# Fusing the expert-gate scores and the row transpose of the second normalised activations into one matrix product, with the row buffers, PSUM use and scatter schedule adjusted

A Trainium2 kernel in Tile, reviewed for correctness before it was run.

## The reference

~~~python
import numpy as np
import jax
import jax.numpy as jnp
def _softmax(x, axis=-1):
    return jax.nn.softmax(x, axis=axis)
def _gelu(x):
    return jax.nn.gelu(x, approximate=True)
def _silu(x):
    return jax.nn.silu(x)
def _sigmoid(x):
    return jax.nn.sigmoid(x)
def _layernorm(x, axis=-1, eps=1e-05):
    m = jnp.mean(x, axis=axis, keepdims=True)
    v = jnp.var(x, axis=axis, keepdims=True)
    return (x - m) / jnp.sqrt(v + eps)
def _scatter_add(tgt, idx, src, axis=0):
    return tgt.at[idx].add(src)
def _segment_sum(src, seg, n):
    return jax.ops.segment_sum(src, seg, n)
kernel_name = 'mk_adaln_d1_jaxref_r8_e8062f'
def setup_inputs(seed: int=0):
    np.random.seed(seed)
    _w = jnp.asarray
    def _L0_attn_setup():
        import jax, jax.numpy as jnp
        import numpy as np
        H = 16
        W = 32
        D_MODEL = 128
        D_FF = 512
        EPS = 1e-05
        def _layernorm(x, g, b):
            mu = jnp.mean(x, axis=-1, keepdims=True)
            var = jnp.mean(jnp.square(x - mu), axis=-1, keepdims=True)
            return (x - mu) * jax.lax.rsqrt(var + EPS) * g + b
        def _sliding_attn(q, k, v, w):
            B, Hh, S, d = q.shape
            nc = S // w
            qc = q.reshape(B, Hh, nc, w, d)
            kp = jnp.pad(k, ((0, 0), (0, 0), (w, w), (0, 0)))
            vp = jnp.pad(v, ((0, 0), (0, 0), (w, w), (0, 0)))
            idx = (jnp.arange(nc) * w)[:, None] + jnp.arange(3 * w)[None, :]
            kc = kp[:, :, idx, :]
            vc = vp[:, :, idx, :]
            scores = jnp.einsum('bhcqd,bhckd->bhcqk', qc, kc)
            q_pos = jnp.arange(nc)[:, None, None] * w + jnp.arange(w)[None, :, None]
            k_pos = jnp.arange(nc)[:, None, None] * w - w + jnp.arange(3 * w)[None, None, :]
            rel = k_pos - q_pos
            valid = (jnp.abs(rel) <= w) & (k_pos >= 0) & (k_pos < S)
            scores = jnp.where(valid[None, None], scores, jnp.float32(-1000000000.0))
            p = jax.nn.softmax(scores, axis=-1)
            out = jnp.einsum('bhcqk,bhckd->bhcqd', p, vc)
            return out.reshape(B, Hh, S, d)
        key = jax.random.key(seed)
        ks = jax.random.split(key, 8)
        B, S = (2, 512)
        src = jax.random.normal(ks[0], (B, S, D_MODEL), dtype=jnp.float32)
        ln1_g = jnp.ones((D_MODEL,), jnp.float32)
        ln1_b = jnp.zeros((D_MODEL,), jnp.float32)
        ln2_g = jnp.ones((D_MODEL,), jnp.float32)
        ln2_b = jnp.zeros((D_MODEL,), jnp.float32)
        W1 = jax.random.normal(ks[1], (D_MODEL, D_FF), jnp.float32) * 0.02
        b1 = jnp.zeros((D_FF,), jnp.float32)
        W2 = jax.random.normal(ks[2], (D_FF, D_MODEL), jnp.float32) * 0.02
        b2 = jnp.zeros((D_MODEL,), jnp.float32)
        return {'src': src, 'ln1_g': ln1_g, 'ln1_b': ln1_b, 'ln2_g': ln2_g, 'ln2_b': ln2_b, 'W1': W1, 'b1': b1, 'W2': W2, 'b2': b2}
    _L0_attn_in = _L0_attn_setup()
    def _L0_ffn_setup():
        import jax, jax.numpy as jnp
        import numpy as np
        TOP_K = 2
        def _ffn(x, w1, b1, w2, b2):
            h = jax.nn.gelu(x @ w1.T + b1, approximate=False)
            return h @ w2.T + b2
        key = jax.random.key(seed)
        ks = jax.random.split(key, 10)
        D, F, E = (128, 512, 8)
        s = 0.02
        return {'x': jax.random.normal(ks[0], (2, 512, D), dtype=jnp.float32), 'gate_w': jax.random.normal(ks[1], (E, D), dtype=jnp.float32) * s, 'w1': jax.random.normal(ks[2], (E, F, D), dtype=jnp.float32) * s, 'b1': jax.random.normal(ks[3], (E, F), dtype=jnp.float32) * s, 'w2': jax.random.normal(ks[4], (E, D, F), dtype=jnp.float32) * s, 'b2': jax.random.normal(ks[5], (E, D), dtype=jnp.float32) * s, 'sw1': jax.random.normal(ks[6], (F, D), dtype=jnp.float32) * s, 'sb1': jax.random.normal(ks[7], (F,), dtype=jnp.float32) * s, 'sw2': jax.random.normal(ks[8], (D, F), dtype=jnp.float32) * s, 'sb2': jax.random.normal(ks[9], (D,), dtype=jnp.float32) * s}
    _L0_ffn_in = _L0_ffn_setup()
    _L0_c = _w((lambda *s: np.random.randn(*s).astype(np.float32) * 0.05)(4, 128))
    _L0_wmod = _w((lambda *s: np.random.randn(*s).astype(np.float32) * 0.05)(128, 6 * 128) * 128 ** (-0.5))
    _d = {'L0_attn_src': _L0_attn_in['src'], 'L0_attn_ln1_g': _L0_attn_in['ln1_g'], 'L0_attn_ln1_b': _L0_attn_in['ln1_b'], 'L0_attn_ln2_g': _L0_attn_in['ln2_g'], 'L0_attn_ln2_b': _L0_attn_in['ln2_b'], 'L0_attn_W1': _L0_attn_in['W1'], 'L0_attn_b1': _L0_attn_in['b1'], 'L0_attn_W2': _L0_attn_in['W2'], 'L0_attn_b2': _L0_attn_in['b2'], 'L0_ffn_gate_w': _L0_ffn_in['gate_w'], 'L0_ffn_w1': _L0_ffn_in['w1'], 'L0_ffn_b1': _L0_ffn_in['b1'], 'L0_ffn_w2': _L0_ffn_in['w2'], 'L0_ffn_b2': _L0_ffn_in['b2'], 'L0_ffn_sw1': _L0_ffn_in['sw1'], 'L0_ffn_sb1': _L0_ffn_in['sb1'], 'L0_ffn_sw2': _L0_ffn_in['sw2'], 'L0_ffn_sb2': _L0_ffn_in['sb2'], 'L0_c': _L0_c, 'L0_wmod': _L0_wmod}
    _x0 = _d['L0_attn_src']
    _d['L0_attn_src'] = jax.random.normal(jax.random.fold_in(jax.random.key(seed), 1), (4, 1024, 128), dtype=_x0.dtype)
    del _x0
    return _d
def reference(L0_attn_src, L0_attn_ln1_g, L0_attn_ln1_b, L0_attn_ln2_g, L0_attn_ln2_b, L0_attn_W1, L0_attn_b1, L0_attn_W2, L0_attn_b2, L0_ffn_gate_w, L0_ffn_w1, L0_ffn_b1, L0_ffn_w2, L0_ffn_b2, L0_ffn_sw1, L0_ffn_sb1, L0_ffn_sw2, L0_ffn_sb2, L0_c, L0_wmod):
    def _L0_attn_ref(src, ln1_g, ln1_b, ln2_g, ln2_b, W1, b1, W2, b2):
        import jax, jax.numpy as jnp
        import numpy as np
        H = 16
        W = 32
        D_MODEL = 128
        D_FF = 512
        EPS = 1e-05
        def _layernorm(x, g, b):
            mu = jnp.mean(x, axis=-1, keepdims=True)
            var = jnp.mean(jnp.square(x - mu), axis=-1, keepdims=True)
            return (x - mu) * jax.lax.rsqrt(var + EPS) * g + b
        def _sliding_attn(q, k, v, w):
            B, Hh, S, d = q.shape
            nc = S // w
            qc = q.reshape(B, Hh, nc, w, d)
            kp = jnp.pad(k, ((0, 0), (0, 0), (w, w), (0, 0)))
            vp = jnp.pad(v, ((0, 0), (0, 0), (w, w), (0, 0)))
            idx = (jnp.arange(nc) * w)[:, None] + jnp.arange(3 * w)[None, :]
            kc = kp[:, :, idx, :]
            vc = vp[:, :, idx, :]
            scores = jnp.einsum('bhcqd,bhckd->bhcqk', qc, kc)
            q_pos = jnp.arange(nc)[:, None, None] * w + jnp.arange(w)[None, :, None]
            k_pos = jnp.arange(nc)[:, None, None] * w - w + jnp.arange(3 * w)[None, None, :]
            rel = k_pos - q_pos
            valid = (jnp.abs(rel) <= w) & (k_pos >= 0) & (k_pos < S)
            scores = jnp.where(valid[None, None], scores, jnp.float32(-1000000000.0))
            p = jax.nn.softmax(scores, axis=-1)
            out = jnp.einsum('bhcqk,bhckd->bhcqd', p, vc)
            return out.reshape(B, Hh, S, d)
        B, S, _ = src.shape
        d_head = D_MODEL // H
        qkv = src.reshape(B, S, H, d_head).transpose(0, 2, 1, 3)
        attn = _sliding_attn(qkv, qkv, qkv, W)
        attn = attn.transpose(0, 2, 1, 3).reshape(B, S, D_MODEL)
        x = _layernorm(src + attn, ln1_g, ln1_b)
        ff = jnp.maximum(x @ W1 + b1, 0.0) @ W2 + b2
        return _layernorm(x + ff, ln2_g, ln2_b)
    def _L0_ffn_ref(x, gate_w, w1, b1, w2, b2, sw1, sb1, sw2, sb2):
        import jax, jax.numpy as jnp
        import numpy as np
        TOP_K = 2
        def _ffn(x, w1, b1, w2, b2):
            h = jax.nn.gelu(x @ w1.T + b1, approximate=False)
            return h @ w2.T + b2
        B, S, D = x.shape
        E = gate_w.shape[0]
        xt = x.reshape(-1, D)
        scores = jax.nn.softmax(xt @ gate_w.T, axis=-1)
        topk_w, topk_idx = jax.lax.top_k(scores, TOP_K)
        out = jnp.zeros_like(xt)
        for e in range(E):
            we = jnp.sum(jnp.where(topk_idx == e, topk_w, 0.0), axis=-1)
            out = out + we[:, None] * _ffn(xt, w1[e], b1[e], w2[e], b2[e])
        out = out + _ffn(xt, sw1, sb1, sw2, sb2)
        return out.reshape(B, S, D)
    x = L0_attn_src
    mod = (_silu(L0_c) @ L0_wmod).reshape(L0_c.shape[0], 6, 1, -1)
    sa, ca, ga, sb, cb, gb = (mod[:, 0], mod[:, 1], mod[:, 2], mod[:, 3], mod[:, 4], mod[:, 5])
    ga = (2 * (ga >= 0) - 1) * jnp.maximum(jnp.abs(ga), 0.25)
    gb = (2 * (gb >= 0) - 1) * jnp.maximum(jnp.abs(gb), 0.25)
    h = _layernorm(x, axis=-1) * (1 + ca) + sa
    x = x + ga * _L0_attn_ref(h, L0_attn_ln1_g, L0_attn_ln1_b, L0_attn_ln2_g, L0_attn_ln2_b, L0_attn_W1, L0_attn_b1, L0_attn_W2, L0_attn_b2)
    h = _layernorm(x, axis=-1) * (1 + cb) + sb
    x = x + gb * _L0_ffn_ref(h, L0_ffn_gate_w, L0_ffn_w1, L0_ffn_b1, L0_ffn_w2, L0_ffn_b2, L0_ffn_sw1, L0_ffn_sb1, L0_ffn_sw2, L0_ffn_sb2)
    return x
_drawn_inputs = setup_inputs
def setup_inputs(seed=0):
    import zlib
    import numpy as np
    out = dict(_drawn_inputs(seed))
    spreads = {'L0_attn_ln1_g': (1.0, 0.2),
     'L0_attn_ln1_b': (0.0, 0.322),
     'L0_attn_ln2_g': (1.0, 0.2),
     'L0_attn_ln2_b': (0.0, 0.288),
     'L0_attn_b1': (0.0, 0.8),
     'L0_attn_b2': (0.0, 0.3)}
    factors = {'L0_attn_W1': 3.68,
     'L0_attn_W2': 2.909,
     'L0_ffn_gate_w': 8.0,
     'L0_ffn_w1': 8.0,
     'L0_ffn_b1': 8.0,
     'L0_ffn_w2': 8.0,
     'L0_ffn_b2': 22.552,
     'L0_ffn_sw1': 4.408,
     'L0_ffn_sb1': 8.0,
     'L0_ffn_sw2': 4.303,
     'L0_ffn_sb2': 8.0}
    for name, (base, spread) in spreads.items():
        noise = np.random.default_rng([zlib.crc32(name.encode()), seed]).standard_normal(out[name].shape)
        drawn = base * np.exp(spread * noise) if base else spread * noise
        out[name] = jnp.asarray(drawn.astype(out[name].dtype))
    for name, factor in factors.items():
        out[name] = (out[name] * factor).astype(out[name].dtype)
    return out
~~~

## The kernel before

This version passed the check below.

Parts that the change does not touch are left out, as marked.

~~~python
from contextlib import ExitStack
import concourse.bass as bass
import concourse.tile as tile
from concourse import mybir
from concourse._compat import with_exitstack
from concourse.masks import make_identity
F32 = mybir.dt.float32
BF16 = mybir.dt.bfloat16
I32 = mybir.dt.int32
AF = mybir.ActivationFunctionType
ALU = mybir.AluOpType
AX = mybir.AxisListType
P = 128
D = 128
B, S = 4, 1024
H, DH = 16, 8
W = 32
QT_N = 64
F = 512
NF = F // P
E = 8
BT = 4
GR = 256
SOON = 5
NSOON = (2 * 512 * SOON - E * (GR - 1)) // GR
REST = 2 * 4096 - NSOON * GR
NBIG = (REST // P - E) // 2
NSMALL = REST // P + E - 1 - 2 * NBIG
NLATE = NBIG + NSMALL
NG = NSOON + NLATE
LIST = 4096 + GR
ROWS = E * LIST + E * GR
WROW = F + NF * D + NF
TPB = S // P
NT = B * TPB
NBLK = NT // BT
LATE = NBLK - 3
EPS = 1e-5
MASKED = -1e9
# ... lines 40 to 58 left out
):
    nc = tc.nc
    cp = ctx.enter_context(tc.tile_pool(name="const", bufs=1))
    def const(name, shape, dtype=F32):
        return cp.tile(shape, dtype, tag=name, name=name)
    one = ctx.enter_context(tc.tile_pool(name="one", bufs=1))
    two = ctx.enter_context(tc.tile_pool(name="two", bufs=2))
    small = ctx.enter_context(tc.tile_pool(name="small", bufs=3))
# ... lines 67 to 69 left out
    def load_x(b, half):
        t0 = b * TPB + half * BT
        nc.sync.dma_start(xr[:, t0 : t0 + BT, :], x_v[b][:, half * BT : (half + 1) * BT, :])
    load_x(0, 0)
    ct = two.tile([P, B], F32, tag="yg", name="ct", bufs=3)
    nc.sync.dma_start(ct, c_t)
    wm = two.tile([P, 6 * D], F32, tag="ex", name="wm", bufs=3)
# ... lines 77 to 83 left out
    psb = ctx.enter_context(tc.tile_pool(name="psb", bufs=3, space=bass.MemoryType.PSUM))
    pss = ctx.enter_context(tc.tile_pool(name="pss", bufs=1, space=bass.MemoryType.PSUM))
    shared_bank = ctx.enter_context(tc.tile_pool(name="psq", bufs=1, space=bass.MemoryType.PSUM)).tile(
# ... lines 87 to 94 left out
    def bank(name, shape=None):
        return pss.tile(shape or [P, 512], F32, tag="bank", name=name)
    def bcast(v, n=BT):
        return v.unsqueeze(1).to_broadcast([P, n, D])
    ones_p = const("ones_p", [P, P], BF16)
    tri_p = const("tri_p", [P, P], BF16)
    nc.vector.memset(ones_p, 1.0)
    def warm(n):
        for k in range(n):
            nc.tensor.matmul(
                shared_bank, lhsT=ones_p, rhs=ones_p.unsqueeze(1).to_broadcast([P, BT, P]),
                start=True, stop=True,
            )
    warm(14)
    ident = const("ident", [P, P])
    make_identity(nc, ident)
    sc = const("sc", [P, B])
    nc.scalar.activation(sc, ct, AF.Silu)
    scb = one.tile([P, BT * P], F32, tag="x1t", name="scb").rearrange("p (b q) -> p b q", q=P)
    nc.vector.tensor_copy(scb, sc.unsqueeze(2).to_broadcast([P, B, P]))
    nhalf = const("nhalf", [P, BT])
    nc.gpsimd.memset(nhalf, -0.5)
    identb = const("identb", [P, P], BF16)
    nc.vector.tensor_copy(identb, ident)
    blk = const("blk", [P, 4])
    nc.vector.tensor_reduce(
        blk, ident.rearrange("p (g j d) -> p j g d", j=4, d=DH), AX.XY, ALU.max
    )
    SUB, PARTS, SPAN = 16, 3, 3 * W
    RQ = SUB + PARTS
# ... lines 125 to 142 left out
    DV = DH + 1
# ... lines 144 to 149 left out
    hot = two.tile([P, SUB], F32, tag="yg", name="hot", bufs=3)
    nc.vector.tensor_reduce(hot, ident.rearrange("p (b r) -> p r b", r=SUB), AX.X, ALU.max)
    h2t = const("h2t", [P, NT * P])
    SETS = 8
    lists = tc.dram_tile([ROWS, D + 2], F32, name="lists")
# ... lines 155 to 157 left out
    blanks = [
        two.tile([P, SETS, D + 2], F32, tag="wg", name=f"blank{k}", bufs=4) for k in range(3)
# ... lines 160 to 164 left out
    def make_lists():
# ... lines 166 to 170 left out
        nc.gpsimd.iota(
            list_of, pattern=[[LIST, E]], base=0, channel_multiplier=0,
            allow_small_or_imprecise_dtypes=True,
        )
        nc.gpsimd.iota(
            place_of, pattern=[[2 * BT * P, NBLK], [1, BT]], base=0, channel_multiplier=2 * BT,
            allow_small_or_imprecise_dtypes=True,
        )
    def clear_lists(e):
# ... lines 180 to 184 left out
        r0 = min(e, E) * LIST + max(e - E, 0) * SETS * P
        end = r0 + (LIST if e < E else SETS * P)
        while r0 < end:
            n = min(SETS, (end - r0) // P)
# ... lines 189 to 198 left out
    nc.sync.dma_start(b1f, ln1_b.partition_broadcast(P))
    fb2 = two.tile([P, D], F32, tag="xt", name="fb2")
    nc.sync.dma_start(fb2, ffb2.partition_broadcast(P))
    gb2 = two.tile([P, 2, D], F32, tag="yg", name="gb2", bufs=3)
    nc.sync.dma_start(gb2[:, 0, :], ln2_g.partition_broadcast(P))
    nc.sync.dma_start(gb2[:, 1, :], ln2_b.partition_broadcast(P))
    f1 = const("f1", [P, F])
    nc.sync.dma_start(f1, ffw1)
    f2 = const("f2", [P, NF, D])
    nc.sync.dma_start(f2, ffw2.rearrange("(c p) d -> p c d", p=P))
    fb1 = const("fb1", [P, NF])
    nc.sync.dma_start(fb1, ffb1)
    gate = const("gate", [P, E])
    nc.sync.dma_start(gate, gate_t)
    for b in range(1, B):
        load_x(b, 0)
        load_x(b, 1)
    b2e = const("b2e", [E + 1, D])
    nc.sync.dma_start(b2e, b2)
    ws = const("ws", [P, WROW])
    nc.sync.dma_start(ws, wcat[E * P : (E + 1) * P, :])
    to_groups(far)
    stats = {}
    BY_SCALAR = "b"
    def measure(src, tag):
        st = small.tile([P, BT, 6], F32, tag="st", name=f"st_{tag}")
        mv = small.tile([P, BT, 2], F32, tag="mv", name=f"mv_{tag}")
        rs = small.tile([P, BT], F32, tag="rs", name=f"rs_{tag}")
        for t in range(BT):
            nc.vector.bn_stats(st[:, t, :], src[:, t, :])
        for t in range(BT):
            nc.vector.bn_aggr(mv[:, t, :], st[:, t, :])
        nc.gpsimd.tensor_scalar(rs, mv[:, :, 1], EPS, None, ALU.add)
        nc.gpsimd.tensor_tensor(rs, rs, nhalf, ALU.pow)
        nm = None
        if tag[0] in BY_SCALAR:
            nm = small.tile([P, BT], F32, tag="nmean", name=f"nm_{tag}")
            nc.gpsimd.tensor_scalar(nm, mv[:, :, 0], -1.0, None, ALU.mult)
            nc.gpsimd.tensor_tensor(nm, nm, rs, ALU.mult)
        stats[tag] = mv, rs, nm
    def apply(dst, src, tag):
        mv, rs, nm = stats.pop(tag)
        for t in range(BT):
            if nm is not None:
                nc.scalar.activation(
                    dst[:, t, :], src[:, t, :], AF.Identity,
# ... lines 245 to 250 left out
    def wide_bank(name):
        return psb.tile([P, 2, 512], F32, tag="big", name=name)[:, 0, :]
    def turned(dst, src, scale, shift, name, space=bank):
        pt = space(name)
        for t in range(BT):
            nc.tensor.transpose(pt[:, t * P : (t + 1) * P], src[:, t, :], ident)
        nc.scalar.activation(dst, pt, AF.Identity, bias=shift, scale=scale)
    modt = const("modt", [P, 4, B])
    mod = const("mod", [P, B, 3, D])
    early = one.tile([P, NF * BT * P], F32, tag="hf", name="early")
    early = early.rearrange("p (s b a d) -> p s b a d", s=2, b=B, d=D)
    raw, signs = early[:, 0, :, :, :], early[:, 1, :, :, :]
    def modulation_columns():
        pm = bank("pmt")
        for k, a in enumerate((0, 1, 3, 4)):
            nc.tensor.matmul(
                pm[:, k * B : (k + 1) * B], lhsT=wm[:, a * D : (a + 1) * D], rhs=sc,
                start=True, stop=True,
            )
        pm = pm[:, 0 : 4 * B].rearrange("p (k b) -> p k b", b=B)
        nc.vector.tensor_copy(modt, pm)
        for k in (1, 3):
            nc.vector.tensor_scalar(modt[:, k, :], modt[:, k, :], 1.0, None, ALU.add)
    def modulation_rows():
        pm = psb.tile([P, B, 2, D], F32, tag="big", name="pmr")
        for b in range(B):
            for k, a in enumerate((2, 5)):
                nc.tensor.matmul(
                    pm[:, b, k, :], lhsT=scb[:, b, :], rhs=wm[:, a * D : (a + 1) * D],
                    start=True, stop=True, skip_group_check=True,
                )
        return pm
# ... lines 283 to 299 left out
    def half_of(b, half):
        t0 = b * TPB + half * BT
        return xr[:, t0 : t0 + BT, :]
    def measure_x(b, half):
        measure(half_of(b, half), f"a{b}_{half}")
    def apply_x(b, half):
        if (b, half) == (0, 1):
            n4 = two.tile([P, BT, D], F32, tag="y", name="n4_0_1")
        else:
            n4 = one.tile([P, BT, D], F32, tag="n4", name=f"n4_{b}_{half}")
        apply(n4, half_of(b, half), f"a{b}_{half}")
        normed[b, half] = n4
    def keys(b, half):
        if half == 0:
            heads[b] = (
                two.tile([P, S], F32, tag="kt", name=f"kt{b}"),
                two.tile([P, 4, S], F32, tag="ks", name=f"ks{b}"),
                two.tile([P, 2 * TPB - 2, H // 2, 3, DV], F32, tag="win", name=f"win{b}"),
            )
        kt, ks, _ = heads[b]
        cols = slice(half * BT * P, (half + 1) * BT * P)
        turned(
            kt[:, cols], normed.pop((b, half)), modt[:, 1, b : b + 1], modt[:, 0, b : b + 1],
            f"pk{b}_{half}",
        )
    def spread_keys(b, half, j):
        kt, ks, _ = heads[b]
        cols = slice(half * BT * P, (half + 1) * BT * P)
        if j < 2:
            nc.vector.tensor_scalar(ks[:, j, cols], kt[:, cols], blk[:, j : j + 1], None, ALU.mult)
        else:
            nc.scalar.activation(ks[:, j, cols], kt[:, cols], AF.Copy, scale=blk[:, j : j + 1])
    def make_v(b, half):
        v9 = v9s[b % 2]
        kt = heads[b][0]
        pt = bank(f"pv{b}_{half}")
        for t in range(BT):
            cols = slice((half * BT + t) * P, (half * BT + t + 1) * P)
            nc.tensor.transpose(pt[:, t * P : (t + 1) * P], kt[:, cols], ident)
        pt = pt.rearrange("p (t h s d) -> p t h s d", h=H // 2, s=2, d=DH)
        for s in range(2):
            nc.scalar.copy(
                v9[:, half * BT : (half + 1) * BT, :, 2 * s, 0:DH], pt[:, :, :, s, :]
            )
        if half:
# ... lines 345 to 356 left out
    def scores(i):
        b, t = divmod(i, TPB)
        kt, ks, _ = heads[b]
        ps = [psb.tile([P, 2, 512], F32, tag="big", name=f"s_{i}_{gp}") for gp in range(2)]
        heads_of = lambda g: ps[g // 2][:, g % 2, 0 : 4 * SPAN].rearrange("p (j k) -> p j k", k=SPAN)
        tiles = []
        for c in range(4):
            q0 = t * P + c * W
            k0 = min(max(q0 - W, 0), S - SPAN)
            for g in range(4):
                rows = slice(W * g, W * (g + 1))
                tiles.append((heads_of(g)[W * c : W * (c + 1), :, :], rows, q0, k0))
        for to, rows, q0, k0 in tiles:
            u = (q0 - k0) // W
            mark = nc.tensor.matmul(
                to, lhsT=identb[rows, rows],
                rhs=near[rows, u, :].unsqueeze(1).to_broadcast([W, 4, SPAN]),
# ... lines 374 to 383 left out
    def peaks(i):
        nm = small.tile([P, H], F32, tag="nm", name=f"nm{i}")
# ... lines 386 to 394 left out
    def parts_of(i):
        nm = maxes.pop(i)
        parts = npads[i % 2].rearrange("p j (g r) -> p r g j", r=32)[:, SUB:RQ, :, :]
        rest = small.tile([P, H], F32, tag="rest", name=f"rest{i}")
# ... lines 399 to 405 left out
    def maxima(i):
        if i + 1 < NT:
            pq = spare.pop(i + 1)
        else:
            pq = psb.tile([P, 2, 512], F32, tag="big", name="pq")[:, :, 4 * SPAN : 512]
        pq = pq.bitcast(BF16)
        for j in range(4):
            half = slice(j % 2 * P, (j % 2 + 1) * P)
            nc.tensor.transpose(pq[:, j // 2, half], npads[i % 2][:, j, :], identb)
        nqs[i] = two.tile([P, 4, P], BF16, tag="nq", name=f"nq{i}")
        nc.scalar.copy(nqs[i].rearrange("p (a j) q -> p a (j q)", a=2), pq)
    def exponentials(i):
        b, t = divmod(i, TPB)
        kt, ks, _ = heads[b]
        nq = nqs.pop(i)
        ps = [psb.tile([P, 2, 4, 2, QT_N], F32, tag="big", name=f"st_{i}_{gp}") for gp in range(2)]
        both = offset(t, 0) == offset(t, 1)
        for qi in range(1 if both else 2):
            mine = slice(0, 2) if both else slice(qi, qi + 1)
            for k in range(QT_N // SUB):
                w, sub = 2 * offset(t, qi) + k, slice(SUB * k, SUB * (k + 1))
                for g in range(4):
                    rows = slice(32 * g, 32 * g + RQ)
                    mark = nc.tensor.matmul(
                        ps[g // 2][:, g % 2, :, mine, sub],
                        lhsT=far[rows, w, :],
                        rhs=nq.rearrange("p j (a q) -> p j a q", a=2)[rows, :, mine, sub],
                        start=k == 0 and qi == 0, stop=False, skip_group_check=True,
                    )
        small_done["e", i] = mark
        for qi in range(2):
            q0, k0 = t * P + qi * QT_N, window(t, qi)
            for g in range(4):
                rows = slice(32 * g, 32 * (g + 1))
                nc.tensor.matmul(
                    ps[g // 2][:, g % 2, :, qi, :],
                    lhsT=kt[rows, k0 : k0 + P], rhs=ks[rows, :, q0 : q0 + QT_N],
                    start=False, stop=True, skip_group_check=True,
                )
        exps[i] = ps
    def evaluate(i, gp):
        ex = two.tile([P, 2, 4, 2, QT_N], F32, tag="ex", name=f"ex_{i}_{gp}", bufs=3)
# ... lines 448 to 450 left out
    def values(i):
# ... lines 452 to 454 left out
        for r in range(2):
            for qi in range(2):
                w = 2 * t + qi
                edge = w == 0 or w == 2 * TPB - 1
                v = v9[:, t, :, :, :] if edge else win[:, w - 1, :, :, :]
                for s in (1, 0):
                    for c in range(4):
                        h = 8 * r + 2 * c + s
                        own = v[:, h // 2, s : 2 * s + 1, :].rearrange("p s d -> p (s d)")
                        gp, g2, j = h // 8, h // 4 % 2, h % 4
                        nc.tensor.matmul(
                            o[32 * c : 32 * c + DV * (s + 1), r, qi * QT_N : (qi + 1) * QT_N],
                            lhsT=own, rhs=exps[i, gp][:, g2, j, qi, :],
                            start=s == 1 and r == 0 and qi == 0, stop=s == 0, skip_group_check=True,
                        )
        pos[i] = one.tile([P, 2, P], F32, tag="ot", name=f"ot{i}")
        nc.scalar.copy(pos[i], o)
    def turn_values(i):
        b, t = divmod(i, TPB)
        o = shared_bank[:, 256:512]
        ot = pos.pop(i)
        for r in range(2):
            nc.tensor.transpose(o[:, r * P : (r + 1) * P], ot[:, r, :], ident)
        o = o.rearrange("p (c r) -> p c r", r=32)[:, :, 0 : 2 * DV]
        o = o.rearrange("p c (s d) -> p c s d", d=DV)
        if i % BT == 0:
            blocks[i // BT] = two.tile([P, BT, D], F32, tag="y", name=f"y{i // BT}")
        y = blocks[i // BT][:, i % BT, :].rearrange("p (h s d) -> p h s d", s=2, d=DH)
        rd = small.tile([P, H // 2, 2], F32, tag="rd", name=f"rd{i}")
# ... lines 484 to 495 left out
    def apply_y(m):
        x1 = two.tile([P, BT, D], F32, tag="x1", name=f"x1_{m}")
        apply(x1, blocks.pop(m), f"b{m}")
        kept[m] = (x1,)
    def turn(m, space=bank):
        (x1,) = kept[m]
        x1t = one.tile([P, BT * P], F32, tag="x1t", name=f"x1t_{m}")
        turned(x1t, x1, g1t, b1t, f"px1_{m}", space)
        nc.gpsimd.tensor_tensor(x1, x1, bcast(g1), ALU.mult)
        nc.gpsimd.tensor_tensor(x1, x1, bcast(b1f), ALU.add)
        nc.gpsimd.tensor_tensor(x_of(m), x_of(m), bcast(mod_of(m, 1)), ALU.add)
        hf = one.tile([P, NF, BT * P], F32, tag="hf", name=f"hf_{m}")
        kept[m] = x1, x1t, hf
    def widen(m, c):
        x1, x1t, hf = kept[m]
        pf = bank(f"pf{m}_{c}")
        nc.tensor.matmul(pf, lhsT=f1[:, c * P : (c + 1) * P], rhs=x1t, start=True, stop=True)
        nc.scalar.activation(hf[:, c, :], pf, AF.Relu, bias=fb1[:, c : c + 1])
    def widen_pair(m, c0):
        _, x1t, hf = kept[m]
        pf = psb.tile([P, 2, BT * P], F32, tag="big", name=f"pf{m}_{c0}")
        for c in range(2):
            w = f1[:, (c0 + c) * P : (c0 + c + 1) * P]
            nc.tensor.matmul(pf[:, c, :], lhsT=w, rhs=x1t, start=True, stop=True)
        for c in range(2):
            bias = fb1[:, c0 + c : c0 + c + 1]
            nc.scalar.activation(hf[:, c0 + c, :], pf[:, c, :], AF.Relu, bias=bias)
    def narrow(m, space=bank):
        x1, _, hf = kept[m]
        pg = space(f"pg{m}").rearrange("p (t d) -> p t d", d=D)
        for t in range(BT):
            for c in range(NF):
                nc.tensor.matmul(
                    pg[:, t, :], lhsT=hf[:, c, t * P : (t + 1) * P], rhs=f2[:, c, :],
                    start=c == 0, stop=c == NF - 1,
# ... lines 531 to 544 left out
    def apply_x2(m):
        apply(kept[m][0], x_of(m), f"d{m}")
    def turn_again(m, space=bank):
        x1, _ = kept.pop(m)
        b = m * BT // TPB
        turned(
            h2t[:, m * BT * P : (m + 1) * BT * P], x1, modt[:, 3, b : b + 1], modt[:, 2, b : b + 1],
            f"ph{m}", space,
        )
    routing = {}
    def corner(name):
        return shared_bank
    def score_experts(m, space=bank):
        lg = space(f"pl{m}")[:, 0 : BT * E].rearrange("p (t e) -> p t e", e=E)
        for t in range(BT):
            cols = slice((m * BT + t) * P, (m * BT + t + 1) * P)
            nc.tensor.matmul(lg[:, t, :], lhsT=h2t[:, cols], rhs=gate, start=True, stop=True)
        routing[m] = lg
    def start_route(m):
        lg = routing[m]
        mx = small.tile([P, BT], F32, tag="mx", name=f"mx{m}")
        nc.vector.tensor_reduce(mx, lg, AX.X, ALU.max, negate=True)
        pr = small.tile([P, BT, E], F32, tag="pr", name=f"pr{m}")
        nc.vector.tensor_tensor(pr, lg, mx.unsqueeze(2).to_broadcast([P, BT, E]), ALU.add)
        routing[m] = pr
    def route_exp(m):
        nc.scalar.activation(routing[m], routing[m], AF.Exp)
    def route(m):
        pr = routing[m]
        sm = small.tile([P, BT], F32, tag="sm", name=f"sm{m}")
        nc.vector.tensor_reduce(sm, pr, AX.X, ALU.add)
# ... lines 576 to 579 left out
        gt = small.tile(four, BF16, tag="gt", name=f"gt{m}", bufs=1)
        eq = small.tile(four, BF16, tag="eq", name=f"eq{m}", bufs=1)
# ... lines 582 to 585 left out
        rk = small.tile([P, BT, E], F32, tag="rk", name=f"rk{m}")
# ... lines 587 to 590 left out
        mine = small.tile([P, BT, E], BF16, tag="mine", name=f"mine{m}", bufs=2)
        nc.vector.tensor_scalar(mine, rk, 2.0, None, ALU.is_lt)
        upto = small.tile([P, BT + 1, E], BF16, tag="upto", name=f"upto{m}", bufs=2)
        if m == 0:
            nc.vector.memset(upto[:, 0, :], 0.0)
        else:
            nc.vector.tensor_copy(upto[:, 0, :], counted[m - 1][:, BT, :])
        for t in range(BT):
            nc.vector.tensor_tensor(upto[:, t + 1, :], upto[:, t, :], mine[:, t, :], ALU.add)
        counted[m] = upto
        routing[m] = rk, pr, mine
    counted, listed, mapped = {}, {}, []
    def turn_back(m, space=bank):
        pt = space(f"pb{m}")
        for t in range(BT):
            cols = slice((m * BT + t) * P, (m * BT + t + 1) * P)
            nc.tensor.transpose(pt[:, t * P : (t + 1) * P], h2t[:, cols], ident)
        pt = pt.rearrange("p (t d) -> p t d", d=D)
        rows2 = [
            two.tile([P, BT, D + 2], F32, tag=f"row{k}", name=f"row{m}_{k}") for k in range(2)
        ]
        for k in range(2):
            nc.scalar.copy(rows2[k][:, :, 0:D], pt)
        listed[m] = rows2
    def count(m, space=bank):
        _, _, mine = routing[m]
        both = space(f"pc{m}")
        pc = both[:, 0 : BT * E]
        flat = lambda v: v.rearrange("p t e -> p (t e)")
        nc.tensor.matmul(pc, lhsT=tri_p, rhs=flat(mine), start=True, stop=False)
        nc.tensor.matmul(pc, lhsT=ones_p, rhs=flat(counted[m][:, 0:BT, :]), start=False, stop=True)
        if m in (SOON - 1, NBLK - 1):
            pn = both[:, BT * E : (BT + 1) * E]
            nc.tensor.matmul(pn, lhsT=ones_p, rhs=counted[m][:, BT, :], start=True, stop=True)
            mapped.append(pn)
        routing[m] = (*routing[m], pc.rearrange("p (t e) -> p t e", e=E))
    def locate(m):
        rk, pr, _, pc = routing[m]
        at_row = small.tile([P, BT, E], F32, tag="at_row", name=f"at_row{m}")
        nc.vector.tensor_tensor(
            at_row, pc, list_of.unsqueeze(1).to_broadcast([P, BT, E]), ALU.add
        )
        routing[m] = rk, pr, at_row
    def address(m):
        rk, pr, at_row = routing.pop(m)
        rowf = small.tile([P, 2, BT], F32, tag="rowf", name=f"rowf{m}")
        rowi = small.tile([P, 2, BT], I32, tag="rowi", name=f"rowi{m}")
        for k in range(2):
            row = listed[m][k]
            for v, dst in ((at_row, rowf[:, k, :]), (pr, row[:, :, D])):
                own = small.tile([P, BT, E], F32, tag="own", name=f"own{m}_{k}")
                nc.vector.scalar_tensor_tensor(own, rk, float(k), v, ALU.is_equal, ALU.mult)
                nc.vector.tensor_reduce(dst, own, AX.X, ALU.add)
            nc.vector.tensor_scalar(
                whole(row)[:, :, D + 1], place_of[:, m * BT : (m + 1) * BT], float(k * BT), None,
                ALU.add,
            )
        nc.vector.tensor_copy(rowi, rowf)
        listed[m] = listed[m], rowi
    sent = []
    def alone(inst, group, why):
        tc.declare_no_dep(inst, group=group, reason=why)
        tc.add_to_no_dep_group(group, inst)
    between = const("between", [P, 1])
    def apart():
        nc.gpsimd.memset(between, 0.0)
    def send_one(m, t, k, i=None, part=None):
        rows2, rowi = listed[m]
        apart()
        go_out = nc.gpsimd.indirect_dma_start(
            out=lists, out_offset=bass.IndirectOffsetOnAxis(ap=rowi[:, k, t : t + 1], axis=0),
            in_=rows2[k][:, t, :], in_offset=None,
        )
        alone(go_out.ins, "lists", "every row of the lists is written by one token")
        sent.append(go_out.ins)
        mark = small_done.get((part, i if part == "s" else i and i - 2))
        if mark is not None:
            tc.add_manual_dep(
                go_out.ins, mark.ins.name,
                mybir.DependencyInfo(mybir.DependencyClass.Sync, mybir.DependencyReason.DATA),
                reason="no scatter beside TensorE's small products",
            )
    def send(m, t):
        for k in range(2):
# ... lines 675 to 684 left out
    def start_map():
        big = two.tile([P, 2 * BT * P], F32, tag="ex", name="map", bufs=3)
# ... lines 687 to 692 left out
        ):
            nc.gpsimd.iota(
                v, pattern=[[by, v.shape[1]]], base=base, channel_multiplier=0,
                allow_small_or_imprecise_dtypes=True,
            )
        pn = mapped.pop()
# ... lines 699 to 721 left out
    def soon_map():
# ... lines 723 to 744 left out
        spread(
            big, own, whose, names[:, 0:E], [(slice(0, NSOON), origin)], ahead[:, 0:NSOON],
            begins_soon,
        )
        nc.vector.tensor_scalar(used, first, -1.0, float(NSOON), ALU.mult, ALU.add)
        nc.vector.scalar_tensor_tensor(used, used, 0.0, full, ALU.max, ALU.min)
        nc.vector.tensor_scalar(used, used, float(GR), None, ALU.mult)
        nc.vector.tensor_tensor(base, list_of, used, ALU.add)
    def rest():
        pn, big = mapped.pop(), mapped[0][0]
        nc.vector.tensor_tensor(big[:, 128 : 128 + E], pn, big[:, 312 : 312 + E], ALU.subtract)
    def make_map():
# ... lines 757 to 784 left out
        done = big[:, 456 : 456 + NLATE * E].rearrange("p (g e) -> p g e", e=E)
        kinds = slice(0, NBIG), slice(NBIG, NLATE)
        for k, own in enumerate(kinds):
            size = [P, own.stop - own.start, E]
            nc.vector.tensor_tensor(
                done[:, own, :], last[:, k, :].unsqueeze(1).to_broadcast(size),
                number[:, own].unsqueeze(2).to_broadcast(size), ALU.is_le,
            )
        whose = big[:, 200 : 200 + NLATE]
        nc.vector.tensor_reduce(whose, done, AX.X, ALU.add)
        origin = big[:, 232 : 232 + 2 * (E + 1)].rearrange("p (k e) -> p k e", k=2)
        for k, size in enumerate((GR, P)):
            nc.vector.scalar_tensor_tensor(
                origin[:, k, 0:E], first[:, k, :], float(-size), base, ALU.mult, ALU.add
            )
        nc.vector.scalar_tensor_tensor(
# ... lines 801 to 810 left out
    def after(get, others):
        for inst in others:
            tc.add_manual_dep(
# ... lines 814 to 817 left out
    def fetch(g):
        k, n = order[g]
        table = begins_soon if g < NSOON else begins
        row = nc.sync.value_load(table[0:1, 0, k : k + 1], min_val=0, max_val=ROWS - n * P)
        whose = nc.sync.value_load(table[0:1, 1, k : k + 1], min_val=0, max_val=(E - 1) * P)
        def weights_of():
            wg = two.tile([P, WROW], F32, tag="wg", name=f"wg{g}", bufs=4)
# ... lines 825 to 828 left out
        xg = two.tile([P, 2, D + 2], F32, tag="xg", name=f"xg{g}", bufs=6)[:, 0:n, :]
# ... lines 830 to 840 left out
    def turn_rows(g):
# ... lines 842 to 846 left out
        xt = two.tile([P, GR], F32, tag="xt", name=f"xt{g}")[:, 0 : n * P]
        nc.scalar.copy(xt, pt)
        turned_rows[g] = xt
    def group_up(g):
# ... lines 851 to 853 left out
        hg = two.tile([P, NF, GR], F32, tag="win", name=f"hg{g}")[:, :, 0 : n * P]
        ph = psb.tile([P, NF, GR], F32, tag="big", name=f"ph{g}")[:, :, 0 : n * P]
# ... lines 856 to 864 left out
    def group_down(g):
# ... lines 866 to 875 left out
        yg = two.tile([P, GR // P, D], F32, tag="yg", name=f"yg{g}", bufs=3)
        for j in range(n):
            nc.vector.tensor_scalar(yg[:, j, :], py[:, j, :], xg[:, j, D : D + 1], None, ALU.mult)
        places = small.tile([P, 2, BT], I32, tag="rowi", name=f"places{g}")
# ... lines 880 to 889 left out
    def read(m, parts=1):
        if m == 0:
            read_back[0] = two.tile([P, 4, 2, BT, D], F32, tag="ks", name="back0")
        if m < 4:
            back = read_back[0][:, m, :, :, :]
        else:
            back = two.tile([P, 2, BT, D], F32, tag="wg", name=f"back{m}", bufs=4)
        n = 2 * BT * P
        rows = results[m * n : (m + 1) * n, :].rearrange("(p k t) d -> p k t d", k=2, t=BT)
        for i in range(parts):
            own = slice(i * BT // parts, (i + 1) * BT // parts)
            get = nc.sync.dma_start(back[:, :, own, :], rows[:, :, own, :])
            if m == 0 and i == 0:
                for inst in arrived:
                    tc.add_manual_dep(
# ... lines 905 to 921 left out
    def combine(m, parts=1):
# ... lines 923 to 925 left out
        for i in range(parts):
            own = slice(i * n, (i + 1) * n)
            y0, y1, xs = y[:, 0, own, :], y[:, 1, own, :], x_of(m)[:, own, :]
            if m not in paired:
# ... lines 930 to 935 left out
    def combine_on_top(m, parts):
        y = read_back[m, "own"]
        py = weights.pop((m, "sum"))
        for k in range(2):
            nc.tensor.matmul(
                py.rearrange("p t d -> p (t d)"), lhsT=ident,
                rhs=y[:, k, :, :].rearrange("p t d -> p (t d)"),
                start=False, stop=k == 1, skip_group_check=True,
            )
        n = BT // parts
        for i in range(parts):
            own = slice(i * n, (i + 1) * n)
            y0, xs = y[:, 0, own, :], x_of(m)[:, own, :]
            nc.vector.tensor_tensor(y0, py[:, own, :], bcast(mod_of(m, 2), n), ALU.mult)
            nc.vector.tensor_tensor(xs, xs, y0, ALU.add)
            store(m, own)
    def up(m):
        if m < LATE:
            hg = two.tile([P, NF, BT * P], F32, tag="ks", name=f"hs{m}")
        elif m == NBLK - 1:
            hg = one.tile([P, NF, BT * P], F32, tag="hf", name=f"hs{m}")
        else:
            if m == LATE:
                hidden["late"] = two.tile([P, 2, NF, BT * P], F32, tag="ks", name="hs_late")
            hg = hidden["late"][:, m - LATE, :, :]
        for c0 in range(0, NF, 2):
            ph = psb.tile([P, 2, BT * P], F32, tag="big", name=f"phs{m}_{c0}")
            for c in range(c0, c0 + 2):
                nc.tensor.matmul(
                    ph[:, c - c0, :], lhsT=ws[:, c * P : (c + 1) * P],
                    rhs=h2t[:, m * BT * P : (m + 1) * BT * P], start=True, stop=True,
                )
            for c in range(c0, c0 + 2):
# ... lines 969 to 974 left out
    def weigh(m):
        pw = shared_bank[0 : E + 1, :]
        for t in range(BT):
            nc.tensor.transpose(pw[:, t * P : (t + 1) * P], we[:, m * BT + t, :], ident)
        if m % 2 == 0:
            weights[m // 2] = two.tile([E + 1, 2, BT * P], F32, tag="kt", name=f"wt{m}")
        nc.scalar.copy(weights[m // 2][:, m % 2, :], pw)
    def down(m, space=bank):
        hg = hidden.pop((m, "shared"))
        wt = weights[m // 2][:, m % 2, :]
        py = space(f"py{m}").rearrange("p (t d) -> p t d", d=D)
        for t in range(BT):
            nc.tensor.matmul(
                py[:, t, :], lhsT=wt[:, t * P : (t + 1) * P], rhs=b2e, start=t == 0, stop=False,
                skip_group_check=True,
            )
        for t in range(BT):
            for c in range(NF):
                nc.tensor.matmul(
                    py[:, t, :], lhsT=hg[:, c, t * P : (t + 1) * P],
                    rhs=ws[:, F + c * D : F + (c + 1) * D],
                    start=False, stop=c == NF - 1, skip_group_check=True,
                )
        weights[m, "sum"] = py
    def settle(m):
        py = weights.pop((m, "sum"))
        acc = two.tile([P, BT, D], F32, tag="y", name=f"acc{m}")
# ... lines 1002 to 1026 left out
    SENDS = ((0, 0), (0, 3), (1, 2), (2, 0))
    unsent = {}
    for m in range(NBLK):
# ... lines 1030 to 1032 left out
        at(q + 8, "b", turn, m)
        at(q + 8, "d", widen, m, 0)
        at(q + 9, "a", widen, m, 1)
        at(q + (10 if m < 4 else 9), "w", widen, m, 2)
        at(q + 10, "b", widen, m, 3)
        at(q + 10, "d", narrow, m)
        at(q + 11, "A", add_ff, m)
        at(q + 11, "B", measure_ff, m)
        at(q + 12, "B", apply_ff, m)
        at(q + 13, "c", add_x, m)
        at(q + 14, "B", apply_x2, m)
        at(q + 15, "a", turn_again, m)
        at(q + 15, "d", score_experts, m)
        at(q + 16, "A", start_route, m)
        at(q + (17 if m < 4 else 16), "b", route_exp, m)
        at(q + 17, "B", route, m)
        at(q + 17, "c", turn_back, m)
        at(q + 18, "a", count, m)
        at(q + 18, "B", locate, m)
        at(q + 18, "B", address, m)
        if m == SOON - 1:
            at(q + 18, "B", start_map)
        i, left = q + (20 if m < 4 else 19), [(t, k) for t in range(BT) for k in range(2)]
        while left and i < NT + 3:
            for part, n in zip("se", SENDS[i % 4]):
                for t, k in left[:n]:
                    at(i, part, send_one, m, t, k, i, part)
                left = left[n:]
            i += 1
        unsent[m] = left
    for e in range(E + 2):
        at(4 + 6 * e // 5, "C", clear_lists, e)
        if e < 2:
            at(4 + 6 * e // 5, "C", make_blank, e + 1)
    measure_x(0, 0)
# ... lines 1068 to 1147 left out
    def group():
        g = work[1]
        if g < 0:
            turn_rows(0)
            turn_rows(1)
            group_up(0)
        else:
            if g + 2 < NG:
                turn_rows(g + 2)
# ... lines 1157 to 1161 left out
    add_ff(6)
    turn_again(5, wide_bank)
    weigh(0)
    measure_y(7)
    measure_ff(6)
    soon_map()
    apply_y(7)
    up(0)
    post()
    post()
    weigh(1)
    turn(7, wide_bank)
    up(1)
    apply_ff(6)
    score_experts(5, corner)
    start_route(5)
    route_exp(5)
    post()
    post()
    route(5)
    down(0)
    fetch_soon()
    post()
    add_x(6)
    widen_pair(7, 0)
    post()
    post()
    weigh(2)
    post()
    post()
    widen_pair(7, 2)
    settle(0)
    apply_x2(6)
    down(1, wide_bank)
    turn_back(5, wide_bank)
    count(5, corner)
    place(5)
    narrow(7, wide_bank)
    post()
    turn_again(6, wide_bank)
    group()
    add_ff(7)
    measure_ff(7)
    apply_ff(7)
    add_x(7)
    post()
    group()
    score_experts(6, corner)
    start_route(6)
    route_exp(6)
    settle(1)
    up(2)
    post()
    group()
    up(3)
    post()
    post()
    post()
    post()
    weigh(3)
    down(2, wide_bank)
    route(6)
    count(6, corner)
    turn_back(6, wide_bank)
    place(6)
    apply_x2(7)
    group()
    group()
    settle(2)
    weigh(4)
    post()
    turn_again(7, wide_bank)
    post()
    post()
    post()
    score_experts(7, corner)
    start_route(7)
    route_exp(7)
    route(7)
    down(3, wide_bank)
    post()
    post()
    post()
    count(7, corner)
    turn_back(7, wide_bank)
    place(7)
    group()
    post()
    group()
    post()
    make_map()
    post()
    up(4)
    fetch_late()
    group()
    group()
    settle(3)
    group()
    post()
    post()
    down(4, wide_bank)
    settle(4)
    while work[1] < NG:
        group()
    for m in range(NBLK):
        read(m, 2 if m == 0 else 1)
    up(5)
    weigh(5)
# ... lines 1270 to 1273 left out
    up(7)
    down(6, corner)
    combine(0, 2)
    combine(1)
    for m in range(2, 7):
        add_pair(m)
    down(7, wide_bank)
    for m in range(2, 7):
        combine(m)
    combine_on_top(7, 2)
def kernel(**inputs):
# ... lines 1285 to 1289 left out
    ffn = lambda k: a["L0_ffn_" + k]
    w1 = np.concatenate([ffn("w1"), ffn("sw1")[None]]).transpose(0, 2, 1)
    w2 = np.concatenate([ffn("w2"), ffn("sw2")[None]]).transpose(0, 2, 1)
    b1 = np.concatenate([ffn("b1"), ffn("sb1")[None]])
    split = lambda v: v.reshape(E + 1, NF, P, -1).transpose(0, 2, 1, 3).reshape((E + 1) * P, -1)
    given = {
# ... lines 1296 to 1305 left out
        "wcat": np.concatenate([w1.reshape((E + 1) * P, F), split(w2), split(b1)], axis=1),
        "b2": np.concatenate([ffn("b2"), ffn("sb2")[None]]),
        "c_t": a["L0_c"].T,
        "wmod": a["L0_wmod"],
# ... lines 1310 to 1312 left out
    for name, v in given.items():
        v = np.ascontiguousarray(v)
        arrays[f"in_{name}"] = v
        args.append(
            nc.dram_tensor(f"in_{name}", v.shape, mybir.dt.from_np(v.dtype), kind="ExternalInput").ap()
        )
    args.append(nc.dram_tensor("out_0", (B, S, D), F32, kind="ExternalOutput").ap())
# ... lines 1320 to 1324 left out
~~~

## The change

The gate weights are placed beside the identity in one constant, so a single product of `h2t` with `ident_gate` yields both the token-major rows and the eight expert logits. `take_rows` copies the result from PSUM into the first row buffer in one instruction, and routing reads its logits there. `second_rows` duplicates the rows into the second buffer later. This removes four transposes and one PSUM evacuation per block. Scatters start one step earlier, so a row slot is free when the next block needs it.

~~~diff
--- before.py
+++ after.py
@@ -105,9 +105,10 @@
                 shared_bank, lhsT=ones_p, rhs=ones_p.unsqueeze(1).to_broadcast([P, BT, P]),
                 start=True, stop=True,
             )
     warm(14)
-    ident = const("ident", [P, P])
+    ident_gate = const("ident_gate", [P, D + E])
+    ident, gate = ident_gate[:, 0:D], ident_gate[:, D : D + E]
     make_identity(nc, ident)
     sc = const("sc", [P, B])
     nc.scalar.activation(sc, ct, AF.Silu)
     scb = one.tile([P, BT * P], F32, tag="x1t", name="scb").rearrange("p (b q) -> p b q", q=P)
@@ -207,9 +208,8 @@
     f2 = const("f2", [P, NF, D])
     nc.sync.dma_start(f2, ffw2.rearrange("(c p) d -> p c d", p=P))
     fb1 = const("fb1", [P, NF])
     nc.sync.dma_start(fb1, ffb1)
-    gate = const("gate", [P, E])
     nc.sync.dma_start(gate, gate_t)
     for b in range(1, B):
         load_x(b, 0)
         load_x(b, 1)
@@ -553,14 +553,29 @@
         )
     routing = {}
     def corner(name):
         return shared_bank
-    def score_experts(m, space=bank):
-        lg = space(f"pl{m}")[:, 0 : BT * E].rearrange("p (t e) -> p t e", e=E)
-        for t in range(BT):
-            cols = slice((m * BT + t) * P, (m * BT + t + 1) * P)
-            nc.tensor.matmul(lg[:, t, :], lhsT=h2t[:, cols], rhs=gate, start=True, stop=True)
-        routing[m] = lg
+    def take_rows(m, t0=0, n=2):
+        if t0 == 0:
+            listed[m] = [
+                two.tile([P, BT, D + size], F32, tag=f"row{k}", name=f"row{m}_{k}")
+                for k, size in enumerate((E, 2))
+            ]
+        if n == BT:
+            pt = psb.tile([P, 2, 512], F32, tag="big", name=f"pl{m}")
+        else:
+            pt = bank(f"pl{m}_{t0}", [P, 1, 512])
+        pt = pt[:, :, 0 : 2 * (D + E)].rearrange("p b (t c) -> p b t c", t=2)
+        for t in range(n):
+            cols = slice((m * BT + t0 + t) * P, (m * BT + t0 + t + 1) * P)
+            nc.tensor.matmul(
+                pt[:, t // 2, t % 2, :], lhsT=h2t[:, cols], rhs=ident_gate, start=True, stop=True
+            )
+        row = listed[m][0][:, t0 : t0 + n, :]
+        nc.vector.tensor_copy(row.rearrange("p (b t) c -> p b t c", t=2), pt)
+        routing[m] = listed[m][0][:, :, D : D + E]
+    def second_rows(m):
+        nc.scalar.copy(listed[m][1][:, :, 0:D], listed[m][0][:, :, 0:D])
     def start_route(m):
         lg = routing[m]
         mx = small.tile([P, BT], F32, tag="mx", name=f"mx{m}")
         nc.vector.tensor_reduce(mx, lg, AX.X, ALU.max, negate=True)
@@ -599,20 +614,8 @@
             nc.vector.tensor_tensor(upto[:, t + 1, :], upto[:, t, :], mine[:, t, :], ALU.add)
         counted[m] = upto
         routing[m] = rk, pr, mine
     counted, listed, mapped = {}, {}, []
-    def turn_back(m, space=bank):
-        pt = space(f"pb{m}")
-        for t in range(BT):
-            cols = slice((m * BT + t) * P, (m * BT + t + 1) * P)
-            nc.tensor.transpose(pt[:, t * P : (t + 1) * P], h2t[:, cols], ident)
-        pt = pt.rearrange("p (t d) -> p t d", d=D)
-        rows2 = [
-            two.tile([P, BT, D + 2], F32, tag=f"row{k}", name=f"row{m}_{k}") for k in range(2)
-        ]
-        for k in range(2):
-            nc.scalar.copy(rows2[k][:, :, 0:D], pt)
-        listed[m] = rows2
     def count(m, space=bank):
         _, _, mine = routing[m]
         both = space(f"pc{m}")
         pc = both[:, 0 : BT * E]
@@ -658,9 +661,9 @@
         rows2, rowi = listed[m]
         apart()
         go_out = nc.gpsimd.indirect_dma_start(
             out=lists, out_offset=bass.IndirectOffsetOnAxis(ap=rowi[:, k, t : t + 1], axis=0),
-            in_=rows2[k][:, t, :], in_offset=None,
+            in_=rows2[k][:, t, 0 : D + 2], in_offset=None,
         )
         alone(go_out.ins, "lists", "every row of the lists is written by one token")
         sent.append(go_out.ins)
         mark = small_done.get((part, i if part == "s" else i and i - 2))
@@ -1041,19 +1044,19 @@
         at(q + 12, "B", apply_ff, m)
         at(q + 13, "c", add_x, m)
         at(q + 14, "B", apply_x2, m)
         at(q + 15, "a", turn_again, m)
-        at(q + 15, "d", score_experts, m)
+        at(q + 15, "d", take_rows, m, 0, BT)
         at(q + 16, "A", start_route, m)
         at(q + (17 if m < 4 else 16), "b", route_exp, m)
         at(q + 17, "B", route, m)
-        at(q + 17, "c", turn_back, m)
+        at(q + 17, "c", second_rows, m)
         at(q + 18, "a", count, m)
         at(q + 18, "B", locate, m)
         at(q + 18, "B", address, m)
         if m == SOON - 1:
             at(q + 18, "B", start_map)
-        i, left = q + (20 if m < 4 else 19), [(t, k) for t in range(BT) for k in range(2)]
+        i, left = q + 19, [(t, k) for t in range(BT) for k in range(2)]
         while left and i < NT + 3:
             for part, n in zip("se", SENDS[i % 4]):
                 for t, k in left[:n]:
                     at(i, part, send_one, m, t, k, i, part)
@@ -1172,9 +1175,9 @@
     weigh(1)
     turn(7, wide_bank)
     up(1)
     apply_ff(6)
-    score_experts(5, corner)
+    take_rows(5, 0, BT)
     start_route(5)
     route_exp(5)
     post()
     post()
@@ -1192,9 +1195,9 @@
     widen_pair(7, 2)
     settle(0)
     apply_x2(6)
     down(1, wide_bank)
-    turn_back(5, wide_bank)
+    second_rows(5)
     count(5, corner)
     place(5)
     narrow(7, wide_bank)
     post()
@@ -1205,9 +1208,9 @@
     apply_ff(7)
     add_x(7)
     post()
     group()
-    score_experts(6, corner)
+    take_rows(6, 0, BT)
     start_route(6)
     route_exp(6)
     settle(1)
     up(2)
@@ -1221,9 +1224,9 @@
     weigh(3)
     down(2, wide_bank)
     route(6)
     count(6, corner)
-    turn_back(6, wide_bank)
+    second_rows(6)
     place(6)
     apply_x2(7)
     group()
     group()
@@ -1233,18 +1236,18 @@
     turn_again(7, wide_bank)
     post()
     post()
     post()
-    score_experts(7, corner)
+    take_rows(7, 0, BT)
     start_route(7)
     route_exp(7)
     route(7)
     down(3, wide_bank)
     post()
     post()
     post()
     count(7, corner)
-    turn_back(7, wide_bank)
+    second_rows(7)
     place(7)
     group()
     post()
     group()
~~~

## The check

The check is the build for the chip, then a run in the instruction-level simulator with its race detector on. The run must end, and the outputs must be finite and agree with the reference within bounds. The ways it can end:

A. it passes
B. a data race: two accesses to the same memory (SBUF, PSUM or DRAM) that nothing orders, a PSUM bank conflict among them
C. a semaphore race: a wait that different increments can meet, or an increment or clear that is not ordered with a wait and can change what the wait sees
D. deadlock or hang: instructions wait on each other for ever, whether the build finds the cycle, the simulator stops, or the run times out
E. NaN or inf turns up in an output or on the way
F. wrong values: finite, but they differ from the reference by more than the check allows
G. a read of memory that was never written or still holds another tile's data, or an access out of bounds
H. the build refuses the kernel: no space, an operand or instruction that the hardware rules do not allow, or a check of the builder such as low-precision accumulation
I. the chip stops the program with an error

## The review, before the run

**Constant `ident_gate`.** `make_identity` writes columns 0 to 127 and `nc.sync.dma_start(gate, gate_t)` writes columns 128 to 135. Together they fill the tile before the first `take_rows`. Every reader of `ident` gets a unit-step [128, 128] view, so the transposes, `identb`, `blk`, `hot` and `combine_on_top` see the same values. The DMA touches bytes disjoint from those readers. If tracking were per tile, it would only add an early wait and no cycle. Size is 544 B per partition, equal to the former 512 + 32.

**The product.** With `lhsT=h2t[:, cols]` and `rhs=ident_gate`, the output is [128 tokens, 136]. Columns 0 to 127 are the exact transpose, since each sum is one value times 1.0 plus zeros. Columns 128 to 135 are the old logits.

**PSUM.** Two outputs of 136 fp32 fill 272 of 512 columns in each of two banks, so none crosses a bank. Each has `start=True, stop=True`. The Trainium skill's PSUM page says a first matmul clears bits, not data, so the second output leaves the first intact. The copy reads only `0 : 2 * (D + E)`, which four matmuls have written in full. Pool totals stay at 6 + 1 + 1 = 8 banks.

**The `big` slots.** The loop now takes a third kind of tile from three slots. Its accessors are four matmuls and one copy. Holders of the other slots are finished by `peaks`, `maxima` or `evaluate`. As shown, `maxima(i)` for `i + 1 < NT` uses the spare part of a score tile already allocated, and there none of the three needs a later `big` tile. In the tail, `down(1, wide_bank)` holds a slot across `take_rows(6)`, but only one of the three. No cycle was found.

**Row slots, two per tag.** `row0` of block m is now first written at q+15 instead of q+17, with q = 4m. It needs every scatter from `row0` of block m−2 to be finished.
- Starting at q+19, the `SENDS` pattern gives 2, 0, 3, 3, so all eight are issued by q+22. That is q(m)+14, one step before the new write.
- For m = 3 the steps are 31 to 34, inside `i < NT + 3`. `unsent[3]` is therefore empty, where two were left before. This frees the slot that `take_rows(5)` takes after only two posts.
- `take_rows(6)` needs block 4, whose rows must already be out for `fetch_soon`.
- `take_rows(7)` needs block 5, placed eleven posts earlier. A later send would still not depend on that copy.

`post` and `place` are not shown. An empty `unsent[3]` should be harmless, because `unsent[0]` to `unsent[2]` were already empty.

**Row contents.** `start_route` reads the logits into `pr` before `address` overwrites columns D and D+1. `second_rows` reads only `0:D`, disjoint from those writes. `row1` is [P, BT, 130] and is fully written. The send slices `0 : D + 2`, matching the 130-wide list row, so leftover logits never leave.

**Scatter order.** `address` runs at q+18 and the first send at q+19, tied by data. `clear_lists` ends at step 14, and the first send is at 19. The extra dependency on `small_done` points backward in program order.

**Numerics.** The logits are the same sums and may differ only by summation order. A flip of the second and third expert needs a gap near 1e-6, which is improbable over 4096 tokens.

**Least trusted: SBUF space.** `row0` grows from 2080 to 2176 B, which is +192 B over two slots. A rough count gives about 124 KB for `two`, 13.3 KB for `one`, 4.4 KB for `small` and about 70.6 KB of constants. That is near 212.4 KB, against the about 208 KiB the skill's SBUF page calls usable. A few hundred bytes seem to remain, but hidden constants make this uncertain. Giving `row1` only two extra columns keeps the growth small.

Chances: A 78, B 3, C 1, D 5, E 1, F 2, G 1, H 8, I 1.

Forecast: A

## The result

The version passed the check. It also gave the right result on a Trainium2 chip.

## An earlier try

An earlier version of this change failed with a data race:

~~~text
RaceCondition: Single-core race (core 0)
WRITE(lists_134) without proper synchronization with prior op WRITE(lists_134) that updates None to 16, but this WRITE only waited on None >= 0. Both are SDMA packets (numbered per (queue, engine) ring, over the whole run, in the order their producers registered them): prior is packet #3 on SWDGE queue 0 (qPoolDynamic) engine 0; current is packet #0 on SWDGE queue 0 (qPoolDynamic) engine 2: different SDMA engines of one queue, and nothing but a waited semaphore orders packets across engines. Remedy: wait the earlier DMA's semaphore before issuing the later one, or keep every packet of one dest [cut]
Prior Instruction I-3081 :  PL DMACopy wait:S[DMAHW0_49]>=160 out=[dt.float32@lists_134_set:[[130, 36864], [1, 130]]] in=[dt.float32@row0_0_2479_set:[[544, 128], [1, 136]], dt.int32@rowi0_2963_set:[[8, 128], [1, 1]], R[Pool_last_index_3079]] queue=qPoolDynamic mode=Copy oob_is_err=True cce_op=AluOpType.bypass single_packet=False ant_dge_precooked=False  update:S[DMASW0_49]+=16
[cut]
~~~

From that version to this one:

~~~diff
--- before.py
+++ after.py
@@ -656,19 +656,19 @@
         tc.add_to_no_dep_group(group, inst)
     between = const("between", [P, 1])
     def apart():
         nc.gpsimd.memset(between, 0.0)
     def send_one(m, t, k, i=None, part=None):
         rows2, rowi = listed[m]
         apart()
         go_out = nc.gpsimd.indirect_dma_start(
             out=lists, out_offset=bass.IndirectOffsetOnAxis(ap=rowi[:, k, t : t + 1], axis=0),
-            in_=rows2[k][:, t, :], in_offset=None,
+            in_=rows2[k][:, t, 0 : D + 2], in_offset=None,
         )
         alone(go_out.ins, "lists", "every row of the lists is written by one token")
         sent.append(go_out.ins)
         mark = small_done.get((part, i if part == "s" else i and i - 2))
         if mark is not None:
             tc.add_manual_dep(
                 go_out.ins, mark.ins.name,
                 mybir.DependencyInfo(mybir.DependencyClass.Sync, mybir.DependencyReason.DATA),
                 reason="no scatter beside TensorE's small products",
@@ -1043,18 +1043,19 @@
         at(q + 11, "B", measure_ff, m)
         at(q + 12, "B", apply_ff, m)
         at(q + 13, "c", add_x, m)
         at(q + 14, "B", apply_x2, m)
         at(q + 15, "a", turn_again, m)
         at(q + 15, "d", take_rows, m, 0, BT)
         at(q + 16, "A", start_route, m)
         at(q + (17 if m < 4 else 16), "b", route_exp, m)
         at(q + 17, "B", route, m)
+        at(q + 17, "c", second_rows, m)
         at(q + 18, "a", count, m)
         at(q + 18, "B", locate, m)
         at(q + 18, "B", address, m)
         if m == SOON - 1:
             at(q + 18, "B", start_map)
         i, left = q + 19, [(t, k) for t in range(BT) for k in range(2)]
         while left and i < NT + 3:
             for part, n in zip("se", SENDS[i % 4]):
                 for t, k in left[:n]:
~~~

## Why

**The scatter width.** This is the place the earlier try decides. `lists` has rows of D + 2 = 130 floats, and ROWS = 8·4352 + 8·256 = 36864, as the tool's `[[130, 36864], [1, 130]]` shows. The first row buffer is now D + E = 136 wide.

The earlier try sent `rows2[k][:, t, :]`, and the tool prints the source as `row0_0_2479_set:[[544, 128], [1, 136]]`. Here 544 is BT·136, and `name=f"row{m}_{k}"` makes `row0_0` block 0, choice 0. Each token's 136 floats started at its own row, so the last six reached columns 0 to 5 of the next row. Where another token owns that row, two writes cover the same bytes. The two tokens may be among the 128 of one scatter or in two scatters.

Nothing orders those writes. Between scatters, `send_one` removes the order: it puts every scatter in a no-dependency group with `alone(go_out.ins, "lists", "every row of the lists is written by one token")`. That reason is true only for a source of at most 130 columns. The Trainium skill's page on DMA bandwidth and descriptors says nothing orders DMAs across the 16 engines except a waited completion semaphore, and that no wait can go between two writes of one DMA. The tool reported two unordered writes of `lists_134`.

The final line, `in_=rows2[k][:, t, 0 : D + 2]`, makes the reason true again for both buffers. It also cuts off logits 2 to 7, which remain in columns 130 to 135.

**The second buffer.** `take_rows` writes only the first buffer. Columns 0 to 127 of the second come from `second_rows`. In the earlier try the step schedule did not call it, so for blocks placed by that schedule those columns had no writer. That omission alone was not run; the race was reported first. Now `at(q + 17, "c", second_rows, m)` covers the schedule, and the tail calls it for blocks 5, 6 and 7.

Each call precedes `address` or `place`. This matters because `address` ends with `listed[m] = listed[m], rowi`. A call after that would find the index tile at `listed[m][1]`. Such an order was not run.

**Columns used twice.** Logits sit in `D : D + E`, and `address` later writes columns D and D + 1 of the same tile. `start_route` has by then put the logits, less their maximum, into `pr`, a separate tile, and Tile orders the read before the write.

**PSUM.** Two outputs of 136 columns take 272 of 512 in each of two banks. Each is a complete product with `start=True, stop=True`, and the copy reads just those 272 columns. The second start in a bank clears status bits, not the first output's data.

**Slots.** With q = 4m, scatters starting at q + 19 number 2, 0, 3, 3 and end at q + 22. The slot's next writer is block m+2 at (q + 8) + 15 = q + 23. For block 3 the steps are 31 to 34, so none is left over. With the old start at q + 20, two of block 3's would be left for the tail, where `take_rows(5)` needs that slot. Whether that combination would stall or only wait was not run.

**Not settled.** The earlier try differs from the final version in two places, and the second racing instruction is cut off. The message as shown does not give the bytes the two writes share. The 136-against-130 mismatch explains a write-against-write race on `lists`; the missing call does not. The build's success shows that SBUF suffices but not by how much. The branch of `take_rows` for `n` other than BT is never called in the code shown.

## On a chip

The simulator pass alone leaves open how the chip rounds an fp32 product with the identity, which now carries the rows in place of a transpose, and whether the scatters really land without disturbing one another. The stated result on a Trainium2 chip was right, so neither spoiled that output. No count or timing of chip runs is shown.

## The review in hindsight

The forecast was right. The step that decided it was "The send slices `0 : D + 2`, matching the 130-wide list row", which is one of the two lines that separate this version from the racing one. The other is covered by "`row1` is [P, BT, 130] and is fully written", though the call in the step schedule is not cited there.

The reason given is true but incomplete. The review concluded "so leftover logits never leave" and did not say what else a wider source would do. It did not connect the width to `alone(...)`, whose stated reason depends on it. With 136 columns each token's row from the first buffer reaches six floats into the next list row, and the declaration removes the ordering between the sends. Both lines were on the page.

SBUF space was named the least-trusted place, on an estimate that hidden constants made uncertain, and the build did not bear that doubt out. The scatter's width, which the earlier try got wrong, received one clause. The slot count for the scatters, 2, 0, 3, 3 ending one step before the next write, was sound and closed a real suspicion about reuse.

## What to carry to other kernels

When a buffer grows to hold extra columns, find every transfer that takes its whole width and compare that width with the destination's row. A declaration that transfers need no ordering rests on their footprints being disjoint where no other wait orders them, so work those footprints out again whenever a source shape changes. When one function that filled two buffers is split in two, check that both halves are called on every path, in the step schedule as well as in the unrolled tail.
